# A change to a kernel

A Trainium2 kernel in raw Bass. Each change is traced through the code before it is run; then its result is given, and at the end why.

## The inputs

From the reference program:

~~~python
kernel_name = 'mk_gnn_resnorm_d1_gnn_r32_1c1727'
_drawn_inputs = setup_inputs
def setup_inputs(seed: int=0):
    np.random.seed(seed)
    _w = jnp.asarray
    def _rec_inputs():
        import jax
        import jax.numpy as jnp
        _gk = jax.random.key(seed)
        x = -0.001812 + 1 * jax.random.normal(jax.random.fold_in(_gk, 1), (3125, 32), jnp.float32)
        _s = jax.random.randint(jax.random.fold_in(_gk, 2), (25000,), 0, 3125, jnp.int32)
        _d = jax.random.randint(jax.random.fold_in(_gk, 3), (25000,), 0, 3125, jnp.int32)
        _loop = jnp.arange(3125, dtype=jnp.int32)
        src = jnp.concatenate([_s, _d, _loop])
        dst = jnp.concatenate([_d, _s, _loop])
        _o = jnp.argsort(dst, stable=True)
        src = src[_o]
        dst = dst[_o]
        edge_attr_10 = jax.random.uniform(jax.random.fold_in(_gk, 12), (53125, 10), jnp.float32, 0.0, 0.999998)
        edge_attr_3 = 0.00158508 + 0.999651 * jax.random.normal(jax.random.fold_in(_gk, 13), (53125, 3), jnp.float32)
        edge_weight = jax.random.uniform(jax.random.fold_in(_gk, 14), (53125,), jnp.float32, 0.0, 0.999997)
        return (x, src, dst, edge_attr_10, edge_attr_3, edge_weight)
    x, src, dst, edge_attr_10, edge_attr_3, edge_weight = _rec_inputs()
    def _L0_gnn_setup():
        import jax, jax.numpy as jnp
        import numpy as np
        SQRT3 = 3.0 ** 0.5
        def _mlp(emb, w1, w2):
            h = jax.nn.relu(emb @ w1 / jnp.sqrt(jnp.float32(w1.shape[0])))
            return h @ w2 / jnp.sqrt(jnp.float32(w2.shape[0]))
        key = jax.random.key(seed)
        ks = jax.random.split(key, 10)
        N, E = (10000, 5000)
        x = jax.random.normal(ks[0], (N, 32), jnp.float32)
        edge_src = jax.random.randint(ks[1], (E,), 0, N)
        edge_dst = jax.random.randint(ks[2], (E,), 0, N)
        edge_vec = jax.random.normal(ks[3], (E, 3), jnp.float32)
        emb = jax.random.uniform(ks[4], (E, 10), jnp.float32)
        norm = jax.random.uniform(ks[5], (E,), jnp.float32)
        fc1_w1 = jax.random.normal(ks[6], (10, 16), jnp.float32)
        fc1_w2 = jax.random.normal(ks[7], (16, 512), jnp.float32)
        fc2_w1 = jax.random.normal(ks[8], (10, 16), jnp.float32)
        fc2_w2 = jax.random.normal(ks[9], (16, 384), jnp.float32)
        return dict(x=x, edge_src=edge_src, edge_dst=edge_dst, edge_vec=edge_vec, emb=emb, norm=norm, num_nodes=N, fc1_w1=fc1_w1, fc1_w2=fc1_w2, fc2_w1=fc2_w1, fc2_w2=fc2_w2)
    _L0_gnn_all = _L0_gnn_setup()
    _L0_gnn_in = {k: v for k, v in _L0_gnn_all.items() if k in ('fc1_w1', 'fc1_w2', 'fc2_w1', 'fc2_w2')}
    del _L0_gnn_all
    return {'x': x, 'src': src, 'dst': dst, 'edge_attr_10': edge_attr_10, 'edge_attr_3': edge_attr_3, 'edge_weight': edge_weight, 'L0_gnn_fc1_w1': _L0_gnn_in['fc1_w1'], 'L0_gnn_fc1_w2': _L0_gnn_in['fc1_w2'], 'L0_gnn_fc2_w1': _L0_gnn_in['fc2_w1'], 'L0_gnn_fc2_w2': _L0_gnn_in['fc2_w2']}
def setup_inputs(seed=0):
    import zlib
    import numpy as np
    out = dict(_drawn_inputs(seed))
    spreads = {}
    factors = {}
    for name, (base, spread) in spreads.items():
        noise = np.random.default_rng([zlib.crc32(name.encode()), seed]).standard_normal(out[name].shape)
        drawn = base * np.exp(spread * noise) if base else spread * noise
        out[name] = jnp.asarray(drawn.astype(out[name].dtype))
    for name, factor in factors.items():
        out[name] = (out[name] * factor).astype(out[name].dtype)
    return out
~~~

## The kernel

This version passes the check below. Parts that the changes do not touch are left out, as marked.

~~~python
import math
from contextlib import ExitStack
import concourse.bass as bass
from concourse import mybir
F32 = mybir.dt.float32
BF16 = mybir.dt.bfloat16
I32 = mybir.dt.int32
ALU = mybir.AluOpType
ACT = mybir.ActivationFunctionType
AX = mybir.AxisListType
N = 3125
E = 53125
D = 32
TE = 128
T = 4
BE = TE * T
NB = -(-E // BE)
EP = NB * BE
TILES = NB * T
WIN = 42
PARTS = 3
WK = PARTS * WIN
OH = 10
P = 125
NT = N // P
OC = 40
HID = 10
SB = 12
SUPERS = -(-NB // SB)
CHUNK = 32 * NT
CA = 16
TA = CA * T
HALVES = ((0, 13), (13, NT))
SQRT3 = math.sqrt(3.0)
EPS = 1e-5
def program(nc, xp, xt, src_t, dst_t, base_t, bases_row, emb, vec_t, wgt, w1, w2a, w2b, out):
    ctx = ExitStack()
    with ctx:
        def sb(name, shape, dt=F32):
            return ctx.enter_context(nc.sbuf_tensor(name, shape, dt))
        def sem(name):
            return ctx.enter_context(nc.semaphore(name))
# ... lines 43 to 67 left out
        base_f = sb("base_f", [128, NB])
        bases = sb("bases", [1, NB], I32)
        place = sb("place", [128, TILES], BF16)
        wgt_s = sb("wgt_s", [128, TILES])
        r4 = sb("r4", [128, TILES, 4])
        ext = sb("ext", [128, 1])
        misfits = sb("misfits", [1, 1], I32)
        e_dram = nc.dram_tensor("e_dram", (PARTS, NB * HID, BE), BF16, kind="Internal").ap()
        x_dram = nc.dram_tensor("x_dram", (PARTS, N + WIN, D), BF16, kind="Internal").ap()
        xs_r = [sb(f"xs{n}", [128, T, D]) for n in range(4)]
        window_r = [sb(f"window{n}", [WK, D], BF16) for n in range(3)]
        oh_r = [sb(f"oh{n}", [128, T, WK], BF16) for n in range(OH)]
        oht_r = [sb(f"oht{n}", [WK, BE], BF16) for n in range(2)]
        emb_r = [sb(f"emb{n}", [96, BE], BF16) for n in range(3)]
        e_in = sb("e_in", [SB * HID, BE])
        e_rest = sb("e_rest", [SB * HID, BE])
        e_part = sb("e_part", [SB * HID, PARTS, BE], BF16)
        fe_r = [sb(f"fe{n}", [128, T, 4, 32]) for n in range(2)]
        along = sb("along", [128, T, 3, 16])
        pair = sb("pair", [128, T, 16])
        f_r = [sb(f"f{n}", [128, BE]) for n in range(2)]
        h1_r = [sb(f"h1_{n}", [128, BE]) for n in range(2)]
        h2_r = [sb(f"h2_{n}", [128, BE]) for n in range(3)]
        p_s = sb("p_s", [128, 4, BE])
        z_s = sb("z_s", [128, 4, BE])
        u_r = [sb(f"u{n}", [128, BE]) for n in range(2)]
        v_s = sb("v_s", [128, BE], BF16)
        m1 = sb("m1", [128, T, 4, 16])
        m2 = sb("m2", [128, T, 2, 16])
        gsc = sb("gsc", [128, T, 16])
        m4 = sb("m4", [128, T, 3, 8])
        m5 = sb("m5", [128, T, 3, 8])
        ohs_r = [sb(f"ohs{n}", [128, T, WIN]) for n in range(2)]
        acc = sb("acc", [128, 4 * CHUNK])
        eo_all = sb("eo_all", [128, NB, T, OC])
        late = eo_all[:].rearrange("p b t c -> p (b t c)")
        at = [20 * T * OC]
        def early(rows, size):
            first = at[0]
            at[0] += size
            assert at[0] <= NB * T * OC
            return late[0:rows, first:first + size]
        xt_s = early(P, NT * D).rearrange("p (m c) -> p m c", m=NT)
        x_rest = early(P, NT * D).rearrange("p (m c) -> p m c", m=NT)
        x_part = early(P, PARTS * NT * D // 2).bitcast(BF16).rearrange("p (n m c) -> p n m c", n=PARTS, m=NT)
        vt = early(128, 3 * TILES).rearrange("p (e k) -> p e k", k=3)
        n2_t = early(128, TILES)
        nrm_t = early(128, TILES)
        inv_t = early(128, TILES)
        tmp_t = early(128, TILES)
        place_f = early(128, TILES)
        bad = early(128, TILES)
        w1_s = early(96, 2 * 128).rearrange("p (n c) -> p n c", n=2)
        w1_mid = early(96, 128).bitcast(BF16).rearrange("p (n c) -> p n c", n=2)
        w2a_s = early(128, 2 * 128).rearrange("p (n c) -> p n c", n=2)
        xd = sb("xd", [128, T, D])
        dst_w = sb("dst_w", [128, T])
# ... lines 125 to 131 left out
        ps = ctx.enter_context(nc.psum_tensor("ps", [128, 8, 512], F32))
# ... lines 133 to 139 left out
        oht_ps = ps[0:WK, 6, :].bitcast(BF16)[:, 0:BE]
        e_ps = ps[:, 7, :].rearrange("p (t g c) -> p t g c", t=T, g=4)
        src_loaded = sem("src_loaded")
        xt_loaded = sem("xt_loaded")
# ... lines 144 to 191 left out
        h1_ready = sem("h1_ready")
        h2_ready = sem("h2_ready")
        g_done = sem("g_done")
        p_done = sem("p_done")
# ... lines 196 to 203 left out
        gsc_done = sem("gsc_done")
        tanh_done = sem("tanh_done")
        vec_step = sem("vec_step")
        e_free = sem("e_free")
        weighed = sem("weighed")
        eo_done = sem("eo_done")
        ohs_ready = sem("ohs_ready")
        node_done = sem("node_done")
        acc_done = sem("acc_done")
        fb_step = sem("fb_step")
        fb_turn = sem("fb_turn")
        fb_oh = sem("fb_oh")
        fb_mm = sem("fb_mm")
        sums_ready = sem("sums_ready")
        nodes_summed = sem("nodes_summed")
        nodes_turned = sem("nodes_turned")
        squared = sem("squared")
        ln_step = sem("ln_step")
        var_ready = sem("var_ready")
        std_ready = sem("std_ready")
        y_ready = sem("y_ready")
        stored = sem("stored")
        block = ctx.enter_context(nc.Block())
        def real(m):
            return 0 <= m < NB
        STEPS = range(-5, NB + 4)
        @block.sync
        def _(sp):
            def load_window(m):
                if m >= 3:
                    sp.wait_ge(rows_done, m - 2)
                base = sp.value_load(bases[0:1, m:m + 1], min_val=0, max_val=N - 1)
                sp.dma_start(window_r[m % 3][:], x_dram[:, bass.ds(base, WIN), :]).then_inc(window_loaded[m % 3], 16)
            def load_emb(m):
                sp.wait_ge(e_stored, 16 * (m // SB + 1))
                if m >= 3:
                    sp.wait_ge(h2_done, m - 2)
                for first in (0, 32, 64):
                    sp.dma_start(emb_r[m % 3][first:first + PARTS * HID], e_dram[:, m * HID:m * HID + HID, :]
                                 ).then_inc(emb_loaded[m % 3], 16)
            def load_super(q):
                rows = min(SB, NB - SB * q) * HID
                if q >= 1:
                    sp.wait_ge(e_part_ready, PARTS * q)
                sp.dma_start(e_in[0:rows], emb[SB * HID * q:SB * HID * q + rows, :]).then_inc(e_loaded, 16)
            def store_super(q):
                rows = min(SB, NB - SB * q) * HID
                sp.wait_ge(e_part_ready, PARTS * (q + 1))
                sp.dma_start(e_dram[:, SB * HID * q:SB * HID * q + rows, :].rearrange("n r e -> r n e"), e_part[0:rows]
                             ).then_inc(e_stored, 16)
            sp.dma_start(src_i[:, 0:TA], src_t[:, 0:TA]).then_inc(src_loaded, 16)
            sp.dma_start(xt_s, xp.rearrange("(p m) c -> p m c", p=P)).then_inc(xt_loaded, 16)
            load_super(0)
            sp.dma_start(bases[:], bases_row).then_inc(bases_loaded, 16)
            sp.dma_start(w1_s, w1).then_inc(weights_loaded, 16)
            sp.dma_start(w2a_s, w2a).then_inc(weights_loaded, 16)
# ... lines 260 to 277 left out
            sp.dma_start(wgt_s[:], wgt).then_inc(wgt_loaded, 16)
            for i in STEPS:
                if i == 3:
                    sp.dma_start(xt_n[:], xt).then_inc(nodes_loaded, 16)
# ... lines 282 to 294 left out
        def _(pool):
            def gather(m, first, end):
                n = m % 4
                if first == 0 and m >= 4:
                    pool.wait_ge(fe_copied, m - 3)
                if first == 0 and m == CA:
                    pool.wait_ge(src_loaded, 32)
                for t in range(first, end):
                    nc.gpsimd.indirect_dma_start(
                        xs_r[n][:, t, :], None, xp, bass.IndirectOffsetOnAxis(src_i[:, m * T + t:m * T + t + 1], axis=0)
                    ).then_inc(gathered[n], 16)
            def rows_at_destinations(m):
                if m >= 1:
                    pool.wait_ge(rows_final, m)
                for t in range(T):
                    nc.gpsimd.indirect_dma_start(
                        xd[:, t, :], None, xp, bass.IndirectOffsetOnAxis(dst_i[:, m * T + t:m * T + t + 1], axis=0)
                    ).then_inc(dst_gathered, 16)
                pool.wait_ge(dst_gathered, 16 * T * (m + 1))
                pool.wait_ge(rows_copied, m + 1)
                nc.gpsimd.tensor_copy(fe_r[m % 2][:, :, :, 8:16],
                                      xd[:].rearrange("p t (g u) -> p t g u", u=8)).then_inc(rows_final, 1)
            def rest_of_emb(q, n):
                rows = min(SB, NB - SB * q) * HID
                pool.wait_ge(e_part_ready, PARTS * q + n + 1)
                if n == 0:
                    nc.gpsimd.tensor_tensor(e_rest[0:rows], e_in[0:rows], e_part[0:rows, 0, :], ALU.subtract
                                            ).then_inc(e_rest_ready, 1)
                else:
                    nc.gpsimd.tensor_tensor(e_part[0:rows, 2, :], e_rest[0:rows], e_part[0:rows, 1, :], ALU.subtract
                                            ).then_inc(e_part_ready, 1)
            def later_emb(i):
                if i >= 3 and i % SB == 3 and i // SB + 1 < SUPERS:
                    rest_of_emb(i // SB + 1, 0)
                if i >= 4 and i % SB == 4 and i // SB + 1 < SUPERS:
                    rest_of_emb(i // SB + 1, 1)
            def directions(m):
# ... lines 332 to 343 left out
                pool.wait_ge(fe_step, 2 * m + 1)
                nc.gpsimd.tensor_tensor(pair[:], along[:, :, 0, :], along[:, :, 1, :], ALU.add).then_inc(fe_step, 1)
                pool.wait_ge(fe_step, 2 * m + 2)
                nc.gpsimd.tensor_tensor(fe[:, :, 0, 16:32], pair[:], along[:, :, 2, :], ALU.add).then_inc(along_done, 1)
            nc.gpsimd.memset(no_rows[:], 0.0).then_inc(zeroed, 1)
            nc.gpsimd.memset(ones[:], 1.0).then_inc(pool_consts, 1)
            nc.gpsimd.memset(ident[:], 0.0).then_inc(pool_consts, 1)
            nc.gpsimd.iota(iota_i[:], pattern=[[1, P]], base=0, channel_multiplier=0).then_inc(pool_consts, 1)
            nc.gpsimd.iota(rank_i[:], pattern=[[0, PARTS], [1, WIN]], base=0, channel_multiplier=0).then_inc(pool_consts, 1)
            pool.wait_ge(pool_consts, 4)
            nc.gpsimd.affine_select(out=ident[:], in_=ident[:], compare_op=ALU.not_equal, fill=1.0, base=0,
                                    pattern=[[-1, 128]], channel_multiplier=1).then_inc(pool_consts, 1)
            for n in range(3):
# ... lines 357 to 365 left out
            pool.wait_ge(misfits_ready, 1)
            flag = pool.value_load(misfits[0:1, 0:1], min_val=0, max_val=EP)
            with pool.If(flag):
                for i in STEPS:
                    if real(i + 3):
                        rows_at_destinations(i + 3)
# ... lines 372 to 377 left out
            with pool.Else():
                pool.sem_inc(rows_final, NB)
                for i in STEPS:
                    if i < 1:
                        if real(i + 3):
# ... lines 383 to 400 left out
        def _(act):
            def tanhs(k):
                act.wait_ge(gsc_done, k + 1)
                nc.scalar.activation(eo_all[:, k, :, 0:16], gsc[:], ACT.Tanh).then_inc(tanh_done, 1)
            def copy_oht(m):
                act.wait_ge(oht_turned, m + 1)
                if m >= 2:
                    act.wait_ge(rows_done, m - 1)
                nc.scalar.copy(oht_r[m % 2][:], oht_ps).then_inc(oht_copied, 1)
            def copy_f(m):
                act.wait_ge(f_turned, m + 1)
                if m >= 2:
                    act.wait_ge(g_done, m - 1)
                nc.scalar.copy(f_r[m % 2][:], f_ps).then_inc(f_copied, 1)
            def copy_u(k):
                act.wait_ge(s2_done, k + 1)
                if k >= 2:
                    act.wait_ge(tr_done, k - 1)
                nc.scalar.copy(u_r[k % 2][:], s2_ps).then_inc(u_ready, 1)
            def copy_sources(m):
                act.wait_ge(gathered[m % 4], 16 * T * (m // 4 + 1))
                if m >= 2:
                    act.wait_ge(f_turned, m - 1)
                nc.scalar.copy(fe_r[m % 2][:, :, :, 0:8], xs_r[m % 4][:].rearrange("p t (g u) -> p t g u", u=8)
                               ).then_inc(fe_copied, 1)
            def copy_rows(m):
                act.wait_ge(rows_done, m + 1)
                if m >= 2:
                    act.wait_ge(f_turned, m - 1)
                nc.scalar.copy(fe_r[m % 2][:, :, :, 8:16], rows_ps.rearrange("p t (g u) -> p t g u", u=8)
                               ).then_inc(rows_copied, 1)
            def copy_one_hot(k):
                act.wait_ge(oh_made, k + 1)
                if k >= 2:
                    act.wait_ge(node_done, k - 1)
                nc.scalar.copy(ohs_r[k % 2][:], oh_r[k % OH][:, :, 0:WIN]).then_inc(ohs_ready, 1)
            def part_of_v(m, n):
                act.wait_ge(s1_step, 3 * m + n + 1)
                nc.scalar.copy(v_s[:], v_ps).then_inc(v_step, 1)
            def hidden_1(m):
                act.wait_ge(h1_done, m + 1)
                if m >= 2:
                    act.wait_ge(p_done, m - 1)
                nc.scalar.activation(h1_r[m % 2][:], h1_ps, ACT.Relu, scale=1.0 / math.sqrt(10.0)).then_inc(h1_ready, 1)
            def hidden_2(m):
                act.wait_ge(h2_done, m + 1)
                if m >= 3:
                    act.wait_ge(z_done, m - 2)
                nc.scalar.activation(h2_r[m % 3][:], h2_ps, ACT.Relu, scale=1.0 / math.sqrt(10.0)).then_inc(h2_ready, 1)
            def part_of_emb(q, n):
                rows = min(SB, NB - SB * q) * HID
                if n == 0:
                    act.wait_ge(e_loaded, 16 * (q + 1))
                    if q >= 1:
                        act.wait_ge(e_stored, 16 * q)
                else:
                    act.wait_ge(e_rest_ready, q + 1)
                nc.scalar.copy(e_part[0:rows, n, :], (e_in if n == 0 else e_rest)[0:rows]).then_inc(e_part_ready, 1)
            def later_emb(i):
                if i >= 3 and i % SB == 3 and i // SB + 1 < SUPERS:
                    part_of_emb(i // SB + 1, 0)
                if i >= 4 and i % SB == 4 and i // SB + 1 < SUPERS:
                    part_of_emb(i // SB + 1, 1)
            act.dma_start(vt[:, 0:TA, :], vec_t[:, 0:TA, :]).then_inc(vect_loaded, 16)
            act.dma_start(dst_i[:], dst_t).then_inc(dst_loaded, 16)
            act.dma_start(base_i[:], base_t).then_inc(dst_loaded, 16)
            act.wait_ge(warm_set, 1)
            nc.scalar.activation(warmed[:], warm[:], ACT.Sqrt)
            act.wait_ge(n2_ready, 1)
            nc.scalar.activation(nrm_t[:, 0:TA], n2_t[:, 0:TA], ACT.Sqrt).then_inc(norm_ready, 1)
            for n in range(PARTS):
                if n == 0:
                    act.wait_ge(xt_loaded, 16)
                else:
                    act.wait_ge(x_rest_ready, n)
                nc.scalar.copy(x_part[:, n, :, :], xt_s if n == 0 else x_rest).then_inc(x_part_ready, 1)
                if n == 0:
                    part_of_emb(0, 0)
            part_of_emb(0, 1)
            act.wait_ge(e_part_ready, PARTS)
            act.dma_start(e_dram[:, 0:SB * HID, :].rearrange("n r e -> r n e"), e_part[0:SB * HID]).then_inc(e_stored, 16)
            for i in STEPS:
                if real(i + 4):
                    copy_oht(i + 4)
                if real(i - 3):
                    copy_one_hot(i - 3)
                if real(i + 3) and i >= 2:
                    copy_sources(i + 3)
                if real(i - 3):
                    tanhs(i - 3)
                if real(i):
                    part_of_v(i, 0)
                if real(i + 1):
                    hidden_1(i + 1)
                if real(i):
                    part_of_v(i, 1)
                if real(i + 1):
                    hidden_2(i + 1)
                if real(i + 3) and i < 2:
                    copy_sources(i + 3)
                if real(i + 3):
                    copy_rows(i + 3)
                if real(i):
                    part_of_v(i, 2)
                if real(i - 1):
                    copy_u(i - 1)
                if real(i + 2):
                    copy_f(i + 2)
                later_emb(i)
                if i == 2:
                    act.wait_ge(n2_ready, 2)
                    nc.scalar.activation(nrm_t[:, TA:TILES], n2_t[:, TA:TILES], ACT.Sqrt).then_inc(norm_ready, 1)
            nc.scalar.activation(warmed[:], warm[:], ACT.Sqrt)
            for n, (first, end) in enumerate(HALVES):
                act.wait_ge(nodes_turned, n + 1)
# ... lines 516 to 522 left out
        def _(dve):
            setup = [0]
            def link(ins):
                setup[0] += 1
                ins.then_inc(setup_step, 1)
                dve.wait_ge(setup_step, setup[0])
            def one_hot(m):
                nc.vector.tensor_tensor(oh_r[m % OH][:], rank[:].unsqueeze(1).to_broadcast([128, T, WK]),
                                        place[:, T * m:T * m + T].unsqueeze(2).to_broadcast([128, T, WK]),
                                        ALU.is_equal).then_inc(oh_made, 1)
            def rest_of_x(n):
                dve.wait_ge(x_part_ready, n + 1)
                nc.vector.tensor_tensor(x_rest, xt_s if n == 0 else x_rest, x_part[:, n, :, :], ALU.subtract).then_inc(x_rest_ready, 1)
            def directions(step, first, end):
                part = slice(first, end)
                if step == 0:
                    dve.wait_ge(vect_loaded, 16 if first == 0 else 32)
                    return nc.vector.tensor_tensor(r4[:, part, 1:4], vt[:, part], vt[:, part], ALU.mult)
                if step == 1:
                    return nc.vector.tensor_reduce(n2_t[:, part], r4[:, part, 1:4], AX.X, ALU.add)
                if step == 2:
                    dve.wait_ge(norm_ready, 1 if first == 0 else 2)
                    return nc.vector.reciprocal(inv_t[:, part], nrm_t[:, part])
                if step == 3:
                    return nc.vector.tensor_tensor(tmp_t[:, part], n2_t[:, part], inv_t[:, part], ALU.mult)
                if step == 4:
                    return nc.vector.tensor_tensor(tmp_t[:, part], tmp_t[:, part], inv_t[:, part], ALU.mult)
                if step == 5:
                    return nc.vector.tensor_scalar(tmp_t[:, part], tmp_t[:, part], -0.5, 1.5, ALU.mult, ALU.add)
                if step == 6:
                    return nc.vector.tensor_tensor(inv_t[:, part], inv_t[:, part], tmp_t[:, part], ALU.mult)
                return nc.vector.tensor_tensor(r4[:, part, 1:4], vt[:, part],
                                               inv_t[:, part].unsqueeze(2).to_broadcast([128, end - first, 3]), ALU.mult)
            nc.vector.memset(warm[:], 1.0).then_inc(warm_set, 1)
# ... lines 557 to 578 left out
            link(nc.vector.tensor_scalar(bad, place_f, float(WIN), None, ALU.is_ge))
            link(nc.vector.scalar_tensor_tensor(out=bad, in0=place_f, scalar=0.0, in1=bad, op0=ALU.is_lt, op1=ALU.add))
            nc.vector.tensor_reduce(ext[:], bad, AX.X, ALU.add).then_inc(misfit_parts, 1)
            one_hot(1)
            dve.wait_ge(misfit_sum, 1)
            nc.vector.tensor_copy(misfits[:], ps[0:1, 7, 0:1]).then_inc(misfits_ready, 1)
            nc.vector.tensor_copy(iota[:], iota_i[:]).then_inc(consts_ready, 1)
            link(nc.vector.tensor_reduce(strip_sum[:], ident[:].rearrange("p (g c) -> p c g", g=4), AX.X, ALU.add))
            nc.vector.tensor_scalar(centre[:], strip_sum[:], -1.0 / D, None, ALU.add).then_inc(consts_ready, 1)
            link(nc.vector.tensor_reduce(sel_w[:], ident[:].rearrange("p (j c) -> p c j", j=16), AX.X, ALU.add))
            link(nc.vector.memset(sum_m[:, 3:4, :], 0.0))
            nc.vector.tensor_copy(sum_m[:, 0:3, :], sel_w[:].unsqueeze(1).to_broadcast([128, 3, 8])).then_inc(consts_ready, 1)
            c1, c2 = 0.25 / math.sqrt(32.0), 1.0 / 16.0
            dve.wait_ge(weights_loaded, 48)
            link(nc.vector.tensor_copy(w_first[:], w1_s))
            link(nc.vector.tensor_tensor(w1_s, w1_s, w_first[:], ALU.subtract))
            link(nc.vector.tensor_copy(w1_mid, w1_s))
            nc.vector.tensor_copy(w_first[32:64], w1_mid[32:64]).then_inc(weights_ready, 1)
            nc.vector.tensor_tensor(w_first[64:96], w1_s[64:96], w1_mid[64:96], ALU.subtract).then_inc(weights_ready, 1)
            link(nc.vector.tensor_scalar(w_f[:], w2a_s[:, 1, :], c1 * SQRT3, None, ALU.mult))
            nc.vector.scalar_tensor_tensor(out=w_f[:], in0=w2a_s[:, 0, :], scalar=c1, in1=w_f[:], op0=ALU.mult,
                                           op1=ALU.add).then_inc(weights_ready, 1)
            link(nc.vector.tensor_scalar(w_z[:], w_z[:], c2, None, ALU.mult))
            nc.vector.tensor_scalar(w_z[:, 0, 16:24], w_z[:, 0, 16:24], SQRT3, None, ALU.mult).then_inc(weights_ready, 1)
            link(nc.vector.tensor_reduce(of_group[:], ident[:].rearrange("p (g c) -> p g c", g=4), AX.X, ALU.add))
            link(nc.vector.tensor_reduce(of_part[:], ident[:].rearrange("p (g n c) -> p n g c", g=4, n=4), AX.XY, ALU.add))
            nc.vector.tensor_scalar(less[1][:], ident[:], of_part[:, 2:3], -1.0, ALU.mult, ALU.mult).then_inc(rep_step, 1)
            link(nc.vector.tensor_tensor(of_part[:, 0:1], of_part[:, 0:1], of_part[:, 1:2], ALU.add))
            link(nc.vector.tensor_tensor(of_part[:, 1:2], of_part[:, 1:2], of_part[:, 2:3], ALU.add))
            link(nc.vector.tensor_tensor(of_part[:, 0:1], of_part[:, 0:1], of_part[:, 2:3], ALU.add))
            nc.vector.tensor_scalar(less[0][:], ident[:], of_part[:, 1:2], -1.0, ALU.mult, ALU.mult).then_inc(rep_step, 1)
            for g in range(4):
                link(nc.vector.tensor_scalar(sel_g[:, g, :], sel_w[:], of_group[:, g:g + 1], of_part[:, 0:1], ALU.mult, ALU.mult))
                nc.vector.tensor_copy(rep_m[:, g], sel_g[:, g, :].unsqueeze(1).to_broadcast([128, 16, 8])).then_inc(rep_step, 1)
            def products(m):
                dve.wait_ge(g_done, m + 1)
                dve.wait_ge(h1_ready, m + 1)
                nc.vector.tensor_tensor(p_s[:], ps[:, 0:4, :], h1_r[m % 2][:].unsqueeze(1).to_broadcast([128, 4, BE]),
                                        ALU.mult).then_inc(p_done, 1)
            def accumulate(k):
                if k == 0:
                    dve.wait_ge(bases_loaded, 16)
                base = dve.value_load(bases[0:1, k:k + 1], min_val=0, max_val=N - 1)
                dve.wait_ge(node_done, k + 1)
                if k == 0:
                    dve.wait_ge(acc_zeroed, 1)
                nodes = acc[:, bass.ds(base, WIN)]
                nc.vector.tensor_tensor(nodes, nodes, node_ps, ALU.add).then_inc(acc_done, 1)
            def outputs(k):
                gates = eo_all[:, k, :, 0:16]
                dve.wait_ge(tanh_done, k + 1)
                if k == 0:
                    dve.wait_ge(wgt_loaded, 16)
                nc.vector.tensor_tensor(gates, gates, wgt_s[:, T * k:T * k + T].unsqueeze(2).to_broadcast([128, T, 16]),
                                        ALU.mult).then_inc(weighed, 1)
                dve.wait_ge(weighed, k + 1)
                nc.vector.tensor_tensor(eo_all[:, k, :, 16:OC].rearrange("p t (u k) -> p t k u", k=3), m5[:],
                                        eo_all[:, k, :, 0:8].unsqueeze(2).to_broadcast([128, T, 3, 8]),
                                        ALU.mult).then_inc(eo_done, 1)
            def products2(k):
                dve.wait_ge(rep_done, k + 1)
                dve.wait_ge(h2_ready, k + 1)
                nc.vector.tensor_tensor(z_s[:], ps[:, 0:4, :], h2_r[k % 3][:].unsqueeze(1).to_broadcast([128, 4, BE]),
                                        ALU.mult).then_inc(z_done, 1)
            def gates(k):
                dve.wait_ge(tr_done, k + 1)
                if k == 0:
                    dve.wait_ge(r4_ready, 1)
                if k == CA:
                    dve.wait_ge(r4_ready, 2)
                r = r4[:, T * k:T * k + T, :].unsqueeze(3).to_broadcast([128, T, 4, 16])
                nc.vector.tensor_tensor(m1[:], e_ps[:, :, :, 0:16], r, ALU.mult).then_inc(fin_step, 1)
                r = r4[:, T * k:T * k + T, 1:4].unsqueeze(3).to_broadcast([128, T, 3, 8])
                nc.vector.tensor_tensor(m4[:], e_ps[:, :, 0:1, 16:24].to_broadcast([128, T, 3, 8]), r,
                                        ALU.mult).then_inc(vec_step, 1)
                dve.wait_ge(fin_step, 2 * k + 1)
                nc.vector.tensor_tensor(m2[:], m1[:, :, 0:2, :], m1[:, :, 2:4, :], ALU.add).then_inc(fin_step, 1)
                dve.wait_ge(vec_step, k + 1)
                nc.vector.tensor_tensor(m5[:], m4[:], e_ps[:, :, 1:4, 16:24], ALU.add).then_inc(e_free, 1)
                dve.wait_ge(fin_step, 2 * k + 2)
                nc.vector.tensor_tensor(gsc[:], m2[:, :, 0, :], m2[:, :, 1, :], ALU.add).then_inc(gsc_done, 1)
            for i in STEPS:
                if i == NB + 3:
                    flag = dve.value_load(misfits[0:1, 0:1], min_val=0, max_val=EP)
                if real(i):
                    products(i)
                if real(i - 4):
                    accumulate(i - 4)
                if real(i - 3):
                    gates(i - 3)
                if real(i - 1):
                    products2(i - 1)
                if real(i - 3):
                    outputs(i - 3)
                if real(i + 5) and i + 5 >= 2:
                    one_hot(i + 5)
                for step, at_step in enumerate((0, 1, 3, 4, 5, 6, 7, 8)):
                    if i == at_step:
                        if step >= 1 and step != 2:
                            dve.wait_ge(r4_step, step if step < 2 else step - 1)
                        ins = directions(step, TA, TILES)
                        if step == 1:
                            ins.then_inc(n2_ready, 1)
                        elif step == 7:
                            ins.then_inc(r4_ready, 1)
                        else:
                            ins.then_inc(r4_step, 1)
            with dve.If(flag):
                dve.wait_ge(acc_done, NB)
                nc.vector.memset(acc[:], 0.0).then_inc(fb_step, 1)
                dve.wait_ge(fb_step, 1)
                with dve.Fori(0, NB) as i:
                    nc.vector.tensor_copy(dst_w[:], dst_f[:, bass.ds(i * T, T)]).then_inc(fb_step, 1)
                    nc.vector.tensor_copy(eo_s, eo_all[:, bass.ds(i, 1), :, 8:OC].rearrange("p b t d -> p (b t) d")
                                          ).then_inc(fb_step, 1)
                    dve.wait_ge(fb_step, i * (2 + 2 * NT) + 3)
                    dve.sem_inc(fb_turn, 1)
                    with dve.Fori(0, NT) as m:
                        nc.vector.tensor_tensor(oh_w, iota[:].unsqueeze(1).to_broadcast([128, T, P]),
                                                dst_w[:].unsqueeze(2).to_broadcast([128, T, P]), ALU.is_equal).then_inc(fb_oh, 1)
                        dve.wait_ge(fb_oh, i * NT + m + 1)
                        nc.vector.tensor_scalar(dst_w[:], dst_w[:], -float(P), None, ALU.add).then_inc(fb_step, 1)
                        dve.wait_ge(fb_mm, i * NT + m + 1)
                        nodes = acc[0:D, bass.ds(m * P, P)]
                        nc.vector.tensor_tensor(nodes, nodes, ps[0:D, 0, 0:P], ALU.add).then_inc(fb_step, 1)
                        dve.wait_ge(fb_step, i * (2 + 2 * NT) + m * 2 + 5)
                nc.vector.engine_nop().then_inc(sums_ready, 1)
            with dve.Else():
                dve.wait_ge(acc_done, NB)
                nc.vector.engine_nop().then_inc(sums_ready, 1)
            turned = [0]
            def chain(ins):
                turned[0] += 1
                ins.then_inc(ln_step, 1)
                dve.wait_ge(ln_step, turned[0])
# ... lines 714 to 718 left out
            for n, (first, end) in enumerate(HALVES):
                dve.wait_ge(squared, n + 1)
                ins = nc.vector.tensor_reduce(st[:, 5, first:end], sq[:, first:end, :], AX.X, ALU.add)
                if n == 0:
                    turned[0] += 1
                    ins.then_inc(ln_step, 1)
                else:
                    chain(ins)
            nc.vector.tensor_scalar(st[:, 1, :], st[:, 5, :], 1.0 / D, EPS, ALU.mult, ALU.add).then_inc(var_ready, 1)
            dve.wait_ge(std_ready, 1)
            chain(nc.vector.reciprocal(st[:, 3, :], st[:, 2, :]))
            chain(nc.vector.tensor_tensor(st[:, 4, :], st[:, 3, :], st[:, 1, :], ALU.mult))
            chain(nc.vector.tensor_tensor(st[:, 4, :], st[:, 4, :], st[:, 3, :], ALU.mult))
            chain(nc.vector.tensor_scalar(st[:, 4, :], st[:, 4, :], -0.5, 1.5, ALU.mult, ALU.add))
            chain(nc.vector.tensor_tensor(st[:, 3, :], st[:, 3, :], st[:, 4, :], ALU.mult))
            for first, end in HALVES:
                nc.vector.tensor_tensor(yn[:, first:end, :], yn[:, first:end, :],
                                        st[:, 3, first:end].unsqueeze(2).to_broadcast([128, end - first, D]),
                                        ALU.mult).then_inc(y_ready, 1)
        @block.tensor
        def _(pe):
            def turn_one_hot(m):
                pe.wait_ge(oh_made, m + 1)
                if m >= 1:
                    pe.wait_ge(oht_copied, m)
                if m >= 4:
                    pe.wait_ge(h2_ready, m - 3)
                if m >= 8:
                    pe.wait_ge(acc_done, m - 7)
                for t in range(T):
                    last = nc.tensor.transpose(oht_ps[:, TE * t:TE * t + TE], oh_r[m % OH][:, t, :], ident_h[:])
                last.then_inc(oht_turned, 1)
            def turn_features(m):
                pe.wait_ge(along_done, m + 1)
                pe.wait_ge(rows_copied, min(m + 2, NB))
                for t in range(T):
                    last = nc.tensor.transpose(f_ps[:, TE * t:TE * t + TE],
                                               fe_r[m % 2][:, t].rearrange("p g c -> p (g c)"), ident[:])
                last.then_inc(f_turned, 1)
            def sum_1(m):
                pe.wait_ge(p_done, m + 1)
                if m == 0:
                    pe.wait_ge(rep_step, 6)
                if m >= 3:
                    pe.wait_ge(e_free, m - 2)
                for g in range(4):
                    last = nc.tensor.matmul(v_ps[32 * g:32 * g + 32], sum_m[:].rearrange("p n c -> p (n c)"), p_s[:, g, :],
                                            start=True, stop=True)
                last.then_inc(s1_step, 1)
            def less_part(m, n):
                pe.wait_ge(v_step, 3 * m + n + 1)
                nc.tensor.matmul(v_ps, less[n][:], v_s[:], start=False, stop=True, skip_group_check=True).then_inc(s1_step, 1)
            def sum_2(k):
                pe.wait_ge(z_done, k + 1)
                pe.wait_ge(h1_ready, min(k + 3, NB))
                for g in range(4):
                    last = nc.tensor.matmul(s2_ps[32 * g:32 * g + 32], w_z[:, min(g, 1), :], z_s[:, g, :],
                                            start=True, stop=True)
                last.then_inc(s2_done, 1)
            def over_nodes(k):
                pe.wait_ge(eo_done, k + 1)
                pe.wait_ge(h2_ready, min(k + 5, NB))
                for t in range(T):
                    last = nc.tensor.matmul(node_ps[32 * t:32 * t + 32], eo_all[:, k, t, 8:OC], ohs_r[k % 2][:, t, :],
                                            start=True, stop=True)
                last.then_inc(node_done, 1)
            def repeat(k):
                pe.wait_ge(p_done, min(k + 2, NB))
                pe.wait_ge(v_step, 3 * k + 3)
                for g in range(4):
                    last = nc.tensor.matmul(ps[:, g, :], rep_m[32 * g:32 * g + 32, g].rearrange("p j c -> p (j c)"), v_s[32 * g:32 * g + 32],
                                            start=True, stop=True)
                last.then_inc(rep_done, 1)
            def rows(m):
                pe.wait_ge(window_loaded[m % 3], 16 * (m // 3 + 1))
                pe.wait_ge(oht_copied, m + 1)
                if m == 1:
                    pe.wait_ge(rows_copied, 1)
                if m >= 2:
                    pe.wait_ge(f_copied, m - 1)
                for t in range(T):
                    last = nc.tensor.matmul(rows_ps[:, t, :], oht_r[m % 2][:, TE * t:TE * t + TE], window_r[m % 3][:],
                                            start=True, stop=True)
                last.then_inc(rows_done, 1)
            def turn(k):
                pe.wait_ge(u_ready, k + 1)
                pe.wait_ge(v_step, 3 * min(k + 3, NB))
                if k >= 1:
                    pe.wait_ge(e_free, k)
                for t in range(T):
                    last = nc.tensor.transpose(ps[:, 7, TE * t:TE * t + TE], u_r[k % 2][:, TE * t:TE * t + TE], ident[:])
                last.then_inc(tr_done, 1)
            def hidden(m):
                pe.wait_ge(emb_loaded[m % 3], 48 * (m // 3 + 1))
                pe.wait_ge(oht_copied, min(m + 4, NB))
                if m >= 3:
                    pe.wait_ge(u_ready, m - 2)
                nc.tensor.matmul(h1_ps, w_first[:, 0, :], emb_r[m % 3][:], start=True, stop=True).then_inc(h1_done, 1)
                nc.tensor.matmul(h2_ps, w_first[:, 1, :], emb_r[m % 3][:], start=True, stop=True).then_inc(h2_done, 1)
            def first_layer(m):
                pe.wait_ge(f_copied, m + 1)
                if m >= 2:
                    pe.wait_ge(z_done, m - 1)
                for g in range(4):
                    last = nc.tensor.matmul(ps[:, g, :], w_f[32 * g:32 * g + 32], f_r[m % 2][32 * g:32 * g + 32],
                                            start=True, stop=True)
                last.then_inc(g_done, 1)
            def misfits_of_all():
                pe.wait_ge(pool_consts, 5)
                pe.wait_ge(misfit_parts, 1)
                nc.tensor.matmul(ps[0:1, 7, 0:1], ext[:], ones[:], start=True, stop=True).then_inc(misfit_sum, 1)
            def keep_warm(n):
                for _ in range(n):
                    nc.tensor.matmul(ps[:, 0, 0:128], ident[:], ident[:], start=True, stop=True)
            def nodes_themselves():
                pe.wait_ge(nodes_loaded, 16)
                for h in range(2):
                    for g in range(4):
                        nc.tensor.matmul(ps[32 * g:32 * g + 32, 2 + h, 0:CHUNK // 2], centre[32 * g:32 * g + 32],
                                         xt_n[32 * g:32 * g + 32, h * CHUNK // 2:(h + 1) * CHUNK // 2], start=True, stop=False)
            for i in STEPS:
                if real(i - 1):
                    repeat(i - 1)
                if real(i + 4):
                    turn_one_hot(i + 4)
                if i == -4:
                    misfits_of_all()
                    keep_warm(8)
                if real(i):
                    sum_1(i)
                if real(i + 3):
                    rows(i + 3)
                if i == -3:
                    keep_warm(8)
                if i == -1:
                    pe.wait_ge(weights_ready, 4)
                    pe.wait_ge(misfits_ready, 1)
                    pe.wait_ge(consts_ready, 3)
                if real(i + 1):
                    hidden(i + 1)
                if real(i):
                    less_part(i, 0)
                if real(i + 1):
                    first_layer(i + 1)
                if real(i):
                    less_part(i, 1)
                if real(i - 3):
                    over_nodes(i - 3)
                if real(i - 1):
                    sum_2(i - 1)
                if real(i + 2):
                    turn_features(i + 2)
                if real(i - 2):
                    turn(i - 2)
                if i == NB:
                    flag = pe.value_load(misfits[0:1, 0:1], min_val=0, max_val=EP)
                    nodes_themselves()
                    keep_warm(4)
                if i == NB + 1:
                    keep_warm(8)
                if i == NB + 2:
                    keep_warm(4)
            with pe.If(flag):
                with pe.Fori(0, NB) as i:
                    with pe.Fori(0, NT) as m:
                        pe.wait_ge(fb_oh, i * NT + m + 1)
                        for t in range(T):
                            last = nc.tensor.matmul(ps[0:D, 0, 0:P], eo_s[:, t, :], oh_w[:, t, :],
                                                    start=(t == 0), stop=(t == T - 1))
                        last.then_inc(fb_mm, 1)
            with pe.Else():
                pe.nop()
            pe.wait_ge(sums_ready, 1)
            for h in range(2):
                for g in range(4):
                    first = g * CHUNK + h * CHUNK // 2
                    last = nc.tensor.matmul(ps[32 * g:32 * g + 32, 2 + h, 0:CHUNK // 2], centre[:],
                                            acc[:, first:first + CHUNK // 2], start=False, stop=True)
            last.then_inc(nodes_summed, 1)
def kernel(x, src, dst, edge_attr_10, edge_attr_3, edge_weight,
           L0_gnn_fc1_w1, L0_gnn_fc1_w2, L0_gnn_fc2_w1, L0_gnn_fc2_w2):
    import numpy as np
    import concourse.bacc as bacc
    from concourse.bass_utils import run_bass_kernel_spmd
    nc = bacc.Bacc("TRN2", target_bir_lowering=False, num_devices=1)
    def padded(a, fill):
        a = np.asarray(a)
        tail = np.empty((EP - E,) + a.shape[1:], a.dtype)
        tail[:] = fill
        return np.concatenate([a, tail])
    def by_tile(a):
        return a.reshape((TILES, TE) + a.shape[1:]).swapaxes(0, 1)
    x, src, dst = (np.asarray(a) for a in (x, src, dst))
    w11, w12, w21, w22 = (np.asarray(a) for a in (L0_gnn_fc1_w1, L0_gnn_fc1_w2, L0_gnn_fc2_w1, L0_gnn_fc2_w2))
# ... lines 913 to 915 left out
    vec_p, wgt_p = padded(edge_attr_3, 1.0), padded(edge_weight, 0.0)
    base = dst_p[::BE]
    w1 = np.zeros((3, 32, 2, 128), w11.dtype)
    w1[:, 0:PARTS * HID, 0] = np.tile(np.repeat(w11, 8, axis=1), (PARTS, 1))
    w1[:, 0:PARTS * HID, 1] = np.tile(np.repeat(w21, 8, axis=1), (PARTS, 1))
# ... lines 921 to 931 left out
    given = {"xp": xp, "xt": xt.reshape(4, CHUNK, D).swapaxes(1, 2).reshape(128, CHUNK), "src_t": by_tile(src_p), "dst_t": by_tile(dst_p),
             "base_t": np.repeat(base[None], 128, axis=0), "bases_row": base[None],
             "emb": padded(edge_attr_10, 0.0).reshape(NB, BE, HID).swapaxes(1, 2).reshape(NB * HID, BE), "vec_t": by_tile(vec_p), "wgt": by_tile(wgt_p),
             "w1": w1.reshape(96, 2, 128), "w2a": w2a.reshape(128, 2, 128), "w2b": w2b.reshape(128, 64)}
    arrays, args = {}, {}
    for name, a in given.items():
        a = np.ascontiguousarray(a)
        arrays[f"in_{name}"] = a
        args[name] = nc.dram_tensor(f"in_{name}", a.shape, mybir.dt.from_np(a.dtype), kind="ExternalInput").ap()
    args["out"] = nc.dram_tensor("out_y", (N, D), F32, kind="ExternalOutput").ap()
    program(nc, **args)
    r = run_bass_kernel_spmd(nc, [arrays], core_ids=[0])
    return r.results[0]["out_y"]
~~~

## The check

Each version is built for the chip and then run in the instruction-level simulator with its race detector on. The run must end, and the outputs must be finite and agree with the reference within bounds. A version can fail by a data race, a semaphore race, a deadlock, NaN or inf, wrong values, a read of memory that it has not written, or a refusal by the build. The simulator fills memory that was never written with NaN and refuses most reads of bytes that still belong to an earlier tile. The race detector takes semaphore waits and drains, with what follows from them, as order. Queue order serves between TensorE's matmuls and transposes, except in the row-tile case below; on another engine it does not order a compute instruction's write after an earlier compute instruction's read, whatever the distance. It also counts as data races, when nothing orders them, two engines on one PSUM bank and 32-partition quadrant, reads included; two matmuls from different row tiles of one tiling mode into one bank and quadrant; and two Pool instructions in which different Q7 cores both read or both write the same 16 partitions, the cores being counted from each operand's start partition. A wait on an engine's compute instruction covers its earlier compute instructions. Most reads of SBUF or PSUM bytes last written under another tensor's name are refused, padding included.

## Change 1, to the kernel above

~~~diff
--- before.py
+++ after.py
@@ -615,22 +615,24 @@
                 dve.wait_ge(h1_ready, m + 1)
                 nc.vector.tensor_tensor(p_s[:], ps[:, 0:4, :], h1_r[m % 2][:].unsqueeze(1).to_broadcast([128, 4, BE]),
                                         ALU.mult).then_inc(p_done, 1)
-            def accumulate(k):
+            def base_of(k):
                 if k == 0:
                     dve.wait_ge(bases_loaded, 16)
-                base = dve.value_load(bases[0:1, k:k + 1], min_val=0, max_val=N - 1)
+                return dve.value_load(bases[0:1, k:k + 1], min_val=0, max_val=N - 1)
+            def accumulate(k, base):
                 dve.wait_ge(node_done, k + 1)
                 if k == 0:
                     dve.wait_ge(acc_zeroed, 1)
                 nodes = acc[:, bass.ds(base, WIN)]
                 nc.vector.tensor_tensor(nodes, nodes, node_ps, ALU.add).then_inc(acc_done, 1)
-            def outputs(k):
+            def gated(k):
                 gates = eo_all[:, k, :, 0:16]
                 dve.wait_ge(tanh_done, k + 1)
                 if k == 0:
                     dve.wait_ge(wgt_loaded, 16)
                 nc.vector.tensor_tensor(gates, gates, wgt_s[:, T * k:T * k + T].unsqueeze(2).to_broadcast([128, T, 16]),
                                         ALU.mult).then_inc(weighed, 1)
+            def outputs(k):
                 dve.wait_ge(weighed, k + 1)
                 nc.vector.tensor_tensor(eo_all[:, k, :, 16:OC].rearrange("p t (u k) -> p t k u", k=3), m5[:],
                                         eo_all[:, k, :, 0:8].unsqueeze(2).to_broadcast([128, T, 3, 8]),
@@ -662,12 +664,16 @@
                     flag = dve.value_load(misfits[0:1, 0:1], min_val=0, max_val=EP)
                 if real(i):
                     products(i)
-                if real(i - 4):
-                    accumulate(i - 4)
                 if real(i - 3):
                     gates(i - 3)
                 if real(i - 1):
                     products2(i - 1)
+                if real(i - 4):
+                    base = base_of(i - 4)
+                if real(i - 3):
+                    gated(i - 3)
+                if real(i - 4):
+                    accumulate(i - 4, base)
                 if real(i - 3):
                     outputs(i - 3)
                 if real(i + 5) and i + 5 >= 2:
~~~

### Trace

1. The diff, hunk by hunk.
 - Hunk 1a: `accumulate` is split. `base_of(k)` holds `bases_loaded` and the `value_load` of `bases`; `accumulate(k, base)` holds the waits on `node_done` and `acc_zeroed` and the add of `node_ps` into `acc`, which increments `acc_done`.
 - Hunk 1b: `outputs` is split. `gated(k)` waits on `tanh_done` and `wgt_loaded` and multiplies `eo_all[:, k, :, 0:16]` by `wgt_s`, incrementing `weighed`; `outputs(k)` keeps the `weighed` wait and the `m5` product.
 - Hunk 2: the Vector order in step i becomes products(i), gates(i-3), products2(i-1), base_of(i-4), gated(i-3), accumulate(i-4), outputs(i-3), one_hot(i+5). Previously accumulate(i-4) came second.

2. Operands and writers. No operand of any instruction changes. `base` is set under `real(i - 4)` and used under the same condition in the same step, so it is never stale. `bases_loaded` is still waited on at k=0, ahead of the first load. NB = ceil(53125/512) = 104, so the loads run for k = 0 to 103, at i = 4 to 107. The final `flag` load at i = NB+3 = 107 precedes them in that step, as before. Legality closes.

3. Order between `gated` and `outputs`. `accumulate(i-4)` now sits between them and writes only `acc`. `outputs` still has `dve.wait_ge(weighed, k + 1)` before reading the gates. The read-after-write closes on that line.

4. Who waits on `acc_done`, which now comes later? In TensorE, `turn_one_hot(m)` has `if m >= 8: pe.wait_ge(acc_done, m - 7)`. It is called with m = i+4, so from i = 4 on it needs `acc_done` >= i-3, the increment of accumulate(i-4), which is issued in the same step i on Vector. The moved add therefore sits on the path of the current step. What does that add now have ahead of it?

5. First trips on Vector.
 - i=3: products(3), gates(0), products2(2), gated(0), outputs(0), one_hot(8). gated(0) waits `tanh_done` >= 1, from tanhs(0) in ScalarE step 3. That follows `copy_oht(7)`, needing `oht_turned` >= 8 from turn_one_hot(7). With m=7 there is no `acc_done` wait, only `oh_made` >= 8 (one_hot(7), Vector step 2), `oht_copied` >= 7 (step 2) and `h2_ready` >= 4 (hidden_2(3), step 2). This trip closes.
 - i=4: products(4) needs `g_done` >= 5, from first_layer(4) in TensorE step 3. gates(1) needs `tr_done` >= 2, from turn(1) in TensorE step 3, and it gives `gsc_done` = 2. products2(3) needs `rep_done` >= 4, from repeat(3), which is first in TensorE step 4, ahead of turn_one_hot(8); repeat(3) needs `p_done` >= 5, already given by products(4). So Vector reaches base_of(0) and then gated(1).

6. gated(1) at i=4 has `dve.wait_ge(tanh_done, k + 1)`, so `tanh_done` >= 2. Could ScalarE supply that independently? Its step 4 runs in the order `copy_oht(8)`, copy_one_hot(1), copy_sources(7), tanhs(1). The increment to 2 comes only from tanhs(1), behind `copy_oht(8)`. That has `act.wait_ge(oht_turned, m + 1)`, so `oht_turned` >= 9.

7. The ninth `oht_turned` comes from turn_one_hot(8) in TensorE step 4, whose last wait is `acc_done` >= 1. The first `acc_done` comes from accumulate(0), which stands behind gated(1) on the Vector queue. The cycle closes: gated(1) waits for tanhs(1), which queues behind copy_oht(8), which waits for turn_one_hot(8), which waits for accumulate(0), which queues behind gated(1). The Trainium skill states that the Vector and Scalar queues are strict FIFO, and that TensorE's reordering pulls only LDWEIGHTS ahead while matmuls stay in program order; none of these waits can be overtaken.

8. Could another line break the cycle? `acc_done` is incremented nowhere else in printed code, and `tanh_done` only in `tanhs`. The old order had accumulate(0) directly after products(4), needing `node_done` >= 1 from over_nodes(0) in TensorE step 3, so turn_one_hot(8) could proceed before `gated` waited. The cycle belongs to the new order.

9. Remaining places. `node_done` for accumulate(i-4) comes from over_nodes(i-4), TensorE step i-1, and is satisfied. At i=4 `acc_zeroed` is set in lines left out (line unseen), but the wait itself is unchanged. The bank of `node_ps` is left out too; any overlap there would matter only after step 4, which is never passed.

10. Weighing. The build has no new operand to refuse, and earlier steps keep their waits. At i=4 three engines wait on each other on every schedule, with all four edges printed. The forecast is that the run stops in a deadlock at the fifth block's step, before any output.

Verdict before the run: it deadlocks (chance of passing: 2 in 100).

### Result

The version deadlocked.

~~~text
DeadlockException: Deadlock detected!
simulate(): machine quiescent with 14 timeline(s) still parked — deadlock:
  Core 0: ACT waits for PE, PE waits for DVE, DVE waits for ACT.
  The program has branches, so an instruction said to be still to come may never run.
  Core 0: ACT is stuck at I-8856 (EventSemaphore, just before kernel.py:409): oht_turned (Sem145) is 8 and must be >= 9. PE I-16248 (Matmult, kernel.py:755) would add 1, but comes 3 instructions after I-16245, where PE is stuck; 95 more instructions would add to it.
  Core 0: PE is stuck at I-16245 (Matmult, kernel.py:755): acc_done (Sem177) is 0 and must be >= 1. DVE I-12251 (TensorTensor, kernel.py:627) would add 1, but comes 3 instructions after I-12248, where DVE is stuck; 103 more instructions would add to it.
  Core 0: DVE is stuck at I-12248 (TensorTensor, kernel.py:633): tanh_done (Sem170) is 1 and must be >= 2. ACT I-8864 (Activation, kernel.py:404) would add 1, but comes 5 instructions after I-8856, where ACT is stuck; 102 more instructions would add to it.
  Core 0
~~~

## Trying a fix

Step 7 found it: `tanh_done` 1 of 2 holds gated(1), `oht_turned` 8 of 9 `copy_oht(8)`, `acc_done` 0 of 1 turn_one_hot(8). accumulate must precede `gated`; behind `gates`, `e_free` no longer covers it, so `hidden`, likely on its bank, needs `acc_done` too. The message's end is cut.

~~~diff
--- before.py
+++ after.py
@@ -671,9 +671,7 @@
                 if real(i - 4):
                     base = base_of(i - 4)
+                    accumulate(i - 4, base)
                 if real(i - 3):
                     gated(i - 3)
-                if real(i - 4):
-                    accumulate(i - 4, base)
-                if real(i - 3):
                     outputs(i - 3)
                 if real(i + 5) and i + 5 >= 2:
@@ -818,4 +816,6 @@
                 pe.wait_ge(emb_loaded[m % 3], 48 * (m // 3 + 1))
                 pe.wait_ge(oht_copied, min(m + 4, NB))
+                if m >= 5:
+                    pe.wait_ge(acc_done, m - 4)
                 if m >= 3:
                     pe.wait_ge(u_ready, m - 2)
~~~

accumulate(i-4) now needs only `node_done` from TensorE step i-1; products2(i-1) ahead of it needs repeat(i-1), issued before turn_one_hot(i+4). The cycle opens. From i=100 turn_one_hot no longer supplies `acc_done`, and `e_free` comes before the add, so hidden(101) to hidden(103) could meet the read of `node_ps`; the new wait orders them and adds no cycle. Left-out PSUM placements remain the risk. Chance of passing: 91 in 100.

The patched version passed the check.

The run confirms that the cycle is gone; the patched version was not run on a chip. The patch cures it, giving up `gated` between the load of `base` and the add. "needs only `node_done`" is false: at k=0 `accumulate` waits on `acc_zeroed` too, and `base_of` ahead of it waits on `bases_loaded`. The wait in `hidden` guesses at left-out PSUM placement; no run tested it alone, so its need is unproven.

## Why change 1 failed

The deciding rule comes from the code and the Trainium skill: the Vector and Scalar queues are strict FIFO and matmuls keep program order, so no wait in the cycle is overtaken.

Before the change, `accumulate(i-4)` came right after `products(i)`, ahead of that step's wait on `tanh_done`.

A chip would hang too, since the same semaphores and in-order queues form the cycle (not run).

The trace in hindsight. Step 7 decided it by closing the cycle at i = 4, after step 6 placed `tanhs(1)` behind `copy_oht(8)`; the message confirms the same three waits and the counts they need.

Step 10 is false in "all four edges printed": step 7 itself lists five links, three semaphore waits and two queue orders.

Step 9's doubts over `acc_zeroed` and the bank of `node_ps` rested on left-out lines. The failing run stopped before `accumulate(0)` and settled neither; the patched version passed with `acc_zeroed` unchanged and a wait added in `hidden`. The trace did not follow what moving the add behind `gates` takes from `e_free`, which the try weighed.

To carry over. When an instruction whose increment another engine awaits is moved behind a wait, follow that wait back through every in-order queue it crosses, including at the first trip where each conditional wait becomes active (here `m >= 8`), and see whether it needs the moved instruction's own increment.
